# Pacing of the final batch's row scatters issued from GPSIMD in the middle stage

A Trainium2 kernel in raw Bass, reviewed for correctness before it was run.

## The reference

~~~python
import numpy as np
import jax
import jax.numpy as jnp
def _softmax(x, axis=-1):
    return jax.nn.softmax(x, axis=axis)
def _gelu(x):
    return jax.nn.gelu(x, approximate=True)
def _silu(x):
    return jax.nn.silu(x)
def _sigmoid(x):
    return jax.nn.sigmoid(x)
def _layernorm(x, axis=-1, eps=1e-05):
    m = jnp.mean(x, axis=axis, keepdims=True)
    v = jnp.var(x, axis=axis, keepdims=True)
    return (x - m) / jnp.sqrt(v + eps)
def _scatter_add(tgt, idx, src, axis=0):
    return tgt.at[idx].add(src)
def _segment_sum(src, seg, n):
    return jax.ops.segment_sum(src, seg, n)
kernel_name = 'mk_conv_attn_hybrid_d2_conv_nchw512_r4_80571e'
def setup_inputs(seed: int=0):
    np.random.seed(seed)
    _w = jnp.asarray
    def _rec_inputs():
        import jax
        import jax.numpy as jnp
        _gk = jax.random.key(seed)
        x = -0.0002928 + 1 * jax.random.normal(jax.random.fold_in(_gk, 1), (8, 128, 32, 32), jnp.float32)
        return x
    x = _rec_inputs()
    def _L0_conv_setup():
        import jax, jax.numpy as jnp
        import numpy as np
        NUM_HEADS = 8
        HEAD_DIM = 16
        SCALE = HEAD_DIM ** (-0.5)
        key = jax.random.key(seed)
        k_x, k_wp, k_bp, k_wo, k_bo = jax.random.split(key, 5)
        C = 128
        inner = NUM_HEADS * HEAD_DIM
        return {'x': jax.random.normal(k_x, (8, C, 32, 32), dtype=jnp.float32), 'w_proj': jax.random.normal(k_wp, (C, 3 * inner), dtype=jnp.float32) * C ** (-0.5), 'b_proj': jax.random.normal(k_bp, (3 * inner,), dtype=jnp.float32) * 0.02, 'w_out': jax.random.normal(k_wo, (inner, C), dtype=jnp.float32) * inner ** (-0.5), 'b_out': jax.random.normal(k_bo, (C,), dtype=jnp.float32) * 0.02}
    _L0_conv_all = _L0_conv_setup()
    _L0_conv_in = {k: v for k, v in _L0_conv_all.items() if k in ('w_proj', 'b_proj', 'w_out', 'b_out')}
    del _L0_conv_all
    def _L1_attn_setup():
        import jax, jax.numpy as jnp
        import numpy as np
        Q_THRESH = 0.25
        K_THRESH = 0.25
        V_THRESH = 0.3
        MASK_THRESH = 0.1
        NEG_INF = -1000000000.0
        def _spike(u, threshold):
            return (u >= threshold).astype(u.dtype)
        key = jax.random.key(seed)
        k1, k2, k3, k4 = jax.random.split(key, 4)
        B, L, D = (4, 1024, 128)
        x_seq = jax.random.normal(k1, (B, L, D), dtype=jnp.float32)
        Wq = jax.random.normal(k2, (D, D), dtype=jnp.float32) / np.sqrt(D)
        Wk = jax.random.normal(k3, (D, D), dtype=jnp.float32) / np.sqrt(D)
        Wv = jax.random.normal(k4, (D, D), dtype=jnp.float32) / np.sqrt(D)
        return {'x_seq': x_seq, 'Wq': Wq, 'Wk': Wk, 'Wv': Wv}
    _L1_attn_all = _L1_attn_setup()
    _L1_attn_in = {k: v for k, v in _L1_attn_all.items() if k in ('Wq', 'Wk', 'Wv')}
    del _L1_attn_all
    def _L1_ffn_setup():
        import jax, jax.numpy as jnp
        import numpy as np
        E, D, H = (8, 128, 512)
        B, N = (8, 128)
        key = jax.random.key(seed)
        ks = jax.random.split(key, 4)
        def init(k, shape, fan_in):
            return jax.random.normal(k, shape, jnp.float32) * (1.0 / np.sqrt(fan_in))
        return {'x': jax.random.normal(ks[0], (B, N, D), jnp.float32), 'Wr': init(ks[1], (D, E), D), 'br': jnp.zeros((E,), jnp.float32), 'W1': init(ks[2], (E, D, H), D), 'b1': jnp.zeros((E, H), jnp.float32), 'W2': init(ks[3], (E, H, D), H), 'b2': jnp.zeros((E, D), jnp.float32)}
    _L1_ffn_all = _L1_ffn_setup()
    _L1_ffn_in = {k: v for k, v in _L1_ffn_all.items() if k in ('Wr', 'br', 'W1', 'b1', 'W2', 'b2')}
    del _L1_ffn_all
    return {'x': x, 'L0_conv_w_proj': _L0_conv_in['w_proj'], 'L0_conv_b_proj': _L0_conv_in['b_proj'], 'L0_conv_w_out': _L0_conv_in['w_out'], 'L0_conv_b_out': _L0_conv_in['b_out'], 'L1_attn_Wq': _L1_attn_in['Wq'], 'L1_attn_Wk': _L1_attn_in['Wk'], 'L1_attn_Wv': _L1_attn_in['Wv'], 'L1_ffn_Wr': _L1_ffn_in['Wr'], 'L1_ffn_br': _L1_ffn_in['br'], 'L1_ffn_W1': _L1_ffn_in['W1'], 'L1_ffn_b1': _L1_ffn_in['b1'], 'L1_ffn_W2': _L1_ffn_in['W2'], 'L1_ffn_b2': _L1_ffn_in['b2']}
def reference(x, L0_conv_w_proj, L0_conv_b_proj, L0_conv_w_out, L0_conv_b_out, L1_attn_Wq, L1_attn_Wk, L1_attn_Wv, L1_ffn_Wr, L1_ffn_br, L1_ffn_W1, L1_ffn_b1, L1_ffn_W2, L1_ffn_b2):
    import jax
    import jax.numpy as jnp
    def _L0_conv_ref(x, w_proj, b_proj, w_out, b_out):
        import jax, jax.numpy as jnp
        import numpy as np
        NUM_HEADS = 8
        HEAD_DIM = 16
        SCALE = HEAD_DIM ** (-0.5)
        B, C, H, W = x.shape
        N = H * W
        tokens = x.reshape(B, C, N).transpose(0, 2, 1)
        qkv = (tokens @ w_proj + b_proj).reshape(B, N, NUM_HEADS, 3 * HEAD_DIM)
        q, k, v = jnp.split(qkv, 3, axis=-1)
        attn = jnp.einsum('bihd,bjhd->bijh', q, k) * SCALE
        attn = jax.nn.softmax(attn, axis=2)
        res = jnp.einsum('bijh,bjhd->bihd', attn, v).reshape(B, N, NUM_HEADS * HEAD_DIM)
        out = res @ w_out + b_out + tokens
        return out.transpose(0, 2, 1).reshape(B, C, H, W)
    def _L1_attn_ref(x_seq, Wq, Wk, Wv):
        import jax, jax.numpy as jnp
        import numpy as np
        Q_THRESH = 0.25
        K_THRESH = 0.25
        V_THRESH = 0.3
        MASK_THRESH = 0.1
        NEG_INF = -1000000000.0
        def _spike(u, threshold):
            return (u >= threshold).astype(u.dtype)
        B, L, D = x_seq.shape
        u_q = jnp.einsum('bld,ed->ble', x_seq, Wq)
        u_k = jnp.einsum('bld,ed->ble', x_seq, Wk)
        u_v = jnp.einsum('bld,ed->ble', x_seq, Wv)
        s_q = _spike(u_q, Q_THRESH)
        s_k = _spike(u_k, K_THRESH)
        s_v = _spike(u_v, V_THRESH)
        score = jnp.einsum('bld,bmd->blm', s_q, s_k)
        causal = jnp.triu(jnp.ones((L, L), dtype=bool), k=1)
        score = jnp.where(causal, NEG_INF, score)
        router_mask = (score > MASK_THRESH).astype(x_seq.dtype)
        out_spike = jnp.einsum('blm,bmd->bld', router_mask, s_v)
        return out_spike
    def _L1_ffn_ref(x, Wr, br, W1, b1, W2, b2):
        import jax, jax.numpy as jnp
        import numpy as np
        E, D, H = (8, 128, 512)
        B, N = (8, 128)
        b, n, d = x.shape
        xt = x.reshape(-1, d)
        route_prob = jax.nn.softmax(xt.astype(jnp.float32) @ Wr + br, axis=-1)
        routes = jnp.argmax(route_prob, axis=-1)
        p_max = jnp.max(route_prob, axis=-1)
        def expert_step(acc, inp):
            w1, bb1, w2, bb2, e = inp
            h = jax.nn.gelu(xt @ w1 + bb1, approximate=False)
            y = h @ w2 + bb2
            return (acc + y * (routes == e)[:, None].astype(y.dtype), None)
        out, _ = jax.lax.scan(expert_step, jnp.zeros_like(xt), (W1, b1, W2, b2, jnp.arange(E)))
        out = out * (p_max / jax.lax.stop_gradient(p_max))[:, None]
        return out.reshape(b, n, d)
    def _gn(v, G=32, eps=1e-05):
        B_, C_, H_, W_ = v.shape
        g = v.reshape(B_, G, C_ // G, H_, W_)
        m = jnp.mean(g, axis=(2, 3, 4), keepdims=True)
        s = jnp.var(g, axis=(2, 3, 4), keepdims=True)
        return ((g - m) / jnp.sqrt(s + eps)).reshape(v.shape)
    def _ln_c(v, eps=1e-06):
        m = jnp.mean(v, axis=1, keepdims=True)
        s = jnp.var(v, axis=1, keepdims=True)
        return (v - m) / jnp.sqrt(s + eps)
    def _ln_t(v, eps=1e-05):
        m = jnp.mean(v, axis=-1, keepdims=True)
        s = jnp.var(v, axis=-1, keepdims=True)
        return (v - m) / jnp.sqrt(s + eps)
    def _to_tokens(v):
        B_, C_, H_, W_ = v.shape
        return v.reshape(B_, C_, H_ * W_).transpose(0, 2, 1)
    def _from_tokens(t, like):
        B_, C_, H_, W_ = like.shape
        return t.transpose(0, 2, 1).reshape(B_, C_, H_, W_)
    x = _L0_conv_ref(x, L0_conv_w_proj, L0_conv_b_proj, L0_conv_w_out, L0_conv_b_out)
    t = _to_tokens(x)
    t = t + _L1_attn_ref(_ln_t(t), L1_attn_Wq, L1_attn_Wk, L1_attn_Wv)
    t = t + _L1_ffn_ref(_ln_t(t), L1_ffn_Wr, L1_ffn_br, L1_ffn_W1, L1_ffn_b1, L1_ffn_W2, L1_ffn_b2)
    x = _from_tokens(t, x)
    return x
_drawn_inputs = setup_inputs
def setup_inputs(seed=0):
    import zlib
    import numpy as np
    out = dict(_drawn_inputs(seed))
    spreads = {'L1_ffn_br': (0.0, 0.8), 'L1_ffn_b1': (0.0, 2.0), 'L1_ffn_b2': (0.0, 2.0)}
    factors = {'L1_ffn_Wr': 8.0, 'L1_ffn_W1': 8.0, 'L1_ffn_W2': 8.0}
    for name, (base, spread) in spreads.items():
        noise = np.random.default_rng([zlib.crc32(name.encode()), seed]).standard_normal(out[name].shape)
        drawn = base * np.exp(spread * noise) if base else spread * noise
        out[name] = jnp.asarray(drawn.astype(out[name].dtype))
    for name, factor in factors.items():
        out[name] = (out[name] * factor).astype(out[name].dtype)
    return out
~~~

## The kernel before

This version passed the check below.

Parts that the change does not touch are left out, as marked.

~~~python
import concourse.bass as bass
from concourse import mybir
from contextlib import ExitStack
F32 = mybir.dt.float32
BF16 = mybir.dt.bfloat16
I32 = mybir.dt.int32
U32 = mybir.dt.uint32
ALU = mybir.AluOpType
ACT = mybir.ActivationFunctionType
AX = mybir.AxisListType
B, C, N = 8, 128, 1024
HEADS, DH = 8, 16
G = 2
HG = HEADS // G
GROWS = HG * DH
P = 128
KT = N // P
HALF = N // 2
TILES = B * KT
QK_SCALE = DH ** -0.5
Q_THRESH, K_THRESH, V_THRESH, MASK_THRESH = 0.25, 0.25, 0.3, 0.1
LN_EPS = 1e-5
E, HID = 8, 512
HC = HID // P
PARTS = 3
RUN_A = (0, 0, 3)
RUNS_B = [(0, 1, 2), (0, 2, 1)]
A, BB = 0, 64
RUN_ROWS = DH * 3
MROWS = 2
STEPS = UNITS = B * G
QB = HG * KT // 2
STACK_BUFS, TWIN_BUFS = 3, 2
STACK_DMAS, TWIN_DMAS = 9, 6
LEAD_DMAS = 4
BLOCKS = 2 * KT
S_BANKS, M_BANKS = 4, 3
S_KINDS = ("score", "proj", "v", "bias", "back", "mturn", "out")
M_KINDS = ("max", "oturn")
PROBS = 4
COPY_AT = (KT, 0)
AHEAD_FIRST, AHEAD_MAX = 22, 26
OUTS = 4
ROUNDS = ((0, 4), (1, 5), (2, 0), (3, 1), (4, 2), (5, 3))
# ... lines 45 to 117 left out
ORDER = job_order()
USES = [use for job in ORDER for use in begun_by(job)]
S_USE = {use: n for n, use in enumerate(u for u in USES if u[0] in S_KINDS)}
M_USE = {use: n for n, use in enumerate(u for u in USES if u[0] in M_KINDS)}
# ... lines 122 to 130 left out
FILL = fill_counts()
# ... lines 132 to 144 left out
def attention_kernel(nc, sb, psum, sem, x, w_proj, b_proj, w_out, b_out, t_all, mv, ident, identb, parts_dram,
# ... lines 146 to 210 left out
    N_CONST = 4
    PARTS_DMAS = 2 * G
    PUT_DMAS = (2, 3, 2)
# ... lines 214 to 227 left out
    RUNS_AT_A = [(A, *RUN_A)]
    RUNS_AT_B = [(BB, *RUNS_B[0]), (BB + 2 * DH, *RUNS_B[1])]
    RUNS_TWIN = [(0, *RUNS_B[0]), (2 * DH, *RUNS_B[1])]
# ... lines 231 to 691 left out
RING = 7
MASKS = [(m, lo, min(lo + HALF, N)) for m in range(KT) for lo in range((m + 1) * P, N, HALF)]
SCORES = [("mask", i) for i in range(4)] + [("diag", 0)] + [("mask", i) for i in range(4, 7)] + [("diag", 1)]
SCORES += [("mask", i) for i in range(7, len(MASKS))]
ROW = C + 1
REGION = (TILES + 1) * P
SLOTS = TILES + E - 1
FILLERS = E + SLOTS - TILES
# ... lines 700 to 718 left out
    if r >= 1:
        jobs += [("turn2", r - 1, j) for j in range(2)]
    if 0 <= r < B:
        jobs.append(("count", r, 1))
    if r >= 1:
        jobs.append(("logit", r - 1, None))
    if r == B:
        jobs.append(("sum", r - 1, None))
    return jobs
STAGE = [("turn", 0, j) for j in range(2)]
STAGE += [job for r in range(-1, B + 1) for job in round_jobs(r)]
IN_RING = [job for job in STAGE if job[0] not in ("logit", "sum")]
PLACE = {job: n for n, job in enumerate(IN_RING)}
def taker(job):
    return "dve" if job[0] in ("spike", "spike_v", "diag", "count") else "act"
def taken_counts():
    done, counts = {"act": 0, "dve": 0}, {}
    for job in IN_RING:
        done[taker(job)] += 1
        counts[job] = done[taker(job)]
    return counts
TAKEN = taken_counts()
def paces(r):
    jobs = [job for job in round_jobs(r) if job in PLACE]
    return [jobs[k * len(jobs) // KT] for k in range(KT)]
POOL_Z, DVE_Z2 = 4, 4
def scalar_z(b):
    return (KT - POOL_Z) * (b == 2) + (KT * (b - 1) - POOL_Z) * (b > 2)
def middle_stage(nc, sb, psum, sem, w_raw, s_raw, wr, br, t_all, z_all, mv, var1, rstd1, power, z,
                 ident, rows_in, tails, p_max, gain, slot_expert,
                  slot_start, slot_row, tail_row, s_sent, s_tail, s_table, load_weights):
    w_t = sb("w_t", [P, 3, C], F32)
    w_r = sb("w_r", [P, E], F32)
    b_r = sb("b_r", [1, KT, E], F32)
    one_row = sb("one_row", [1, P], F32)
    shift1 = sb("shift1", [P, TILES], F32)
    stats = sb("stats", [P, KT, 6], F32)
    mv2 = sb("mv2", [P, TILES, 2], F32)
    var2 = sb("var2", [P, TILES], F32)
    rstd2 = sb("rstd2", [P, TILES], F32)
    shift2 = sb("shift2", [P, TILES], F32)
    zt = [sb(f"zt{i}", [P, N], F32) for i in range(2)]
    zt2 = [sb(f"zt2_{i}", [P, N], F32) for i in range(2)]
    spikes = [[sb(f"spikes{i}{s}", [P, N], BF16) for s in range(2)] for i in range(2)]
    spikes_v = [sb(f"spikes_v{i}", [P, KT, C], BF16) for i in range(2)]
    diag = [sb(f"diag{i}", [P, KT, P], BF16) for i in range(2)]
    mask = [sb(f"mask{i}", [P, KT, N], BF16) for i in range(2)]
    causal = sb("causal", [P, P], BF16)
    before = sb("before", [P, P], BF16)
    ones = sb("ones", [P, P], BF16)
    rank = sb("rank", [P, E], F32)
    chosen = [sb(f"chosen{i}", [P, KT + 1, E], BF16) for i in range(2)]
    logit = sb("logit", [P, KT, E], F32)
    prob = sb("prob", [P, KT, E], F32)
    work = sb("work", [P, KT, E], F32)
    place = sb("place", [P, KT, E], F32)
    above = sb("above", [P, KT, E], F32)
    own = sb("own", [P, KT, E], F32)
    col = [sb(f"col{i}", [P, KT], F32) for i in range(5)]
    run = [sb(f"run{i}", [P, E], F32) for i in range(2)]
    pos = sb("pos", [P, TILES], U32)
    region = sb("region", [P, E], F32)
    n_e = sb("n_e", [P, E], I32)
    tiles_i = sb("tiles_i", [P, E], I32)
    tiles_e = sb("tiles_e", [P, E], F32)
    end_e = sb("end_e", [P, E], F32)
    gap_e = sb("gap_e", [P, E], F32)
    ones_e = sb("ones_e", [P, E], F32)
    slot_no = sb("slot_no", [P, SLOTS], F32)
    slot_f = sb("slot_f", [P, SLOTS], F32)
    past = sb("past", [P, SLOTS, E], F32)
    bank = [psum(f"bank{i}", [P, HALF], F32) for i in range(RING)]
    ps_small = psum("ps_small", [P, HALF], F32)
    ps_logit = ps_small[:, 0:KT * E]
    ps_sum = ps_small[:, KT * E:(2 * KT + 1) * E]
    s_w = sem("m_w")
    s_c = sem("m_c")
    s_cut = sem("m_cut")
    s_wt = sem("m_wt")
    s_wc = sem("m_wc")
    s_var1 = sem("m_var1")
    s_rstd1 = sem("m_rstd1")
    s_shift1 = sem("m_shift1")
    s_za = sem("m_za")
    s_zp = sem("m_zp")
    s_fill = sem("m_fill")
    s_taken = {"act": sem("m_act"), "dve": sem("m_dve")}
    s_stat = sem("m_stat")
    s_aggr = sem("m_aggr")
    s_var2 = sem("m_var2")
    s_rstd2 = sem("m_rstd2")
    s_shift2 = sem("m_shift2")
    s_z2d = sem("m_z2d")
    s_z2a = sem("m_z2a")
    s_logit = sem("m_logit")
    s_less = sem("m_less")
    s_exp = sem("m_exp")
    s_chosen = sem("m_chosen")
    s_sum = sem("m_sum")
    s_pos = sem("m_pos")
    s_v = sem("m_v")
    N_CONST = 11
    LAST = slice((B - 1) * KT, B * KT)
    def wait_filled(eng, job):
        eng.wait_ge(s_fill, PLACE[job] + 1)
    def wait_taken(eng, job):
        eng.wait_ge(s_taken[taker(job)], TAKEN[job])
    def bank_of(job):
        return bank[PLACE[job] % RING]
    def sync(sp):
        sp.dma_start(w_r[:, :], wr).then_inc(s_w, 16)
        sp.dma_start(b_r[:, :, :], br.unsqueeze(0).unsqueeze(0).broadcast_to([1, KT, E])).then_inc(s_w, 16)
        load_weights(sp)
        sp.wait_ge(s_cut, 4)
        sp.dma_start(rows_in[E * REGION:E * REGION + (FILLERS - E) * P, :].rearrange("(i p) c -> p i c", p=P),
                     tails[:, E:FILLERS, :]).then_inc(s_tail, 16)
        for e in range(E):
            sp.wait_ge(s_pos, B + 1)
            row = sp.value_load(tail_row[0:1, e:e + 1], min_val=0, max_val=E * REGION - P)
            sp.dma_start(rows_in[bass.ds(row, P), :], tails[:, e, :]).then_inc(s_tail, 16)
    def gpsimd(pool):
        def fill(ap, value):
            pool.memset(ap, value).then_inc(s_c, 1)
        def count_up(ap, pattern, base, channel):
            pool.iota(ap, pattern, base=base, channel_multiplier=channel,
                      allow_small_or_imprecise_dtypes=True).then_inc(s_c, 1)
        fill(causal[:, :], 1.0)
        fill(before[:, :], 1.0)
        fill(one_row[:, :], 1.0)
        pool.wait_ge(s_c, 3)
        pool.affine_select(out=causal[:, :], in_=causal[:, :], compare_op=ALU.is_ge, fill=0.0, base=0,
                           pattern=[[1, P]], channel_multiplier=-1).then_inc(s_cut, 1)
        pool.affine_select(out=before[:, :], in_=before[:, :], compare_op=ALU.is_gt, fill=0.0, base=0,
                           pattern=[[1, P]], channel_multiplier=-1).then_inc(s_cut, 1)
        def z_of(b):
            wait_filled(pool, ("turn", b - 2, 0))
            for k in range(POOL_Z):
                t = b * KT + k
                pool.tensor_scalar(z[b % 2][:, k, :], t_all[:, t, :], mv[:, t:t + 1, 0], rstd1[:, t:t + 1],
                                   ALU.subtract, ALU.mult).then_inc(s_zp, 1)
        def scatter(b, k):
            t = b * KT + k
            if k == 0:
                pool.wait_ge(s_pos, b + 1)
                pool.wait_ge(s_z2d, (b + 1) * DVE_Z2)
                pool.wait_ge(s_z2a, (b + 1) * (KT - DVE_Z2))
            pool.indirect_dma_start(rows_in, bass.IndirectOffsetOnAxis(ap=pos[:, t:t + 1], axis=0),
                                    z_all[:, t, :], None).then_inc(s_sent, 16)
        def inverse_root(b):
            cols = slice(b * KT, (b + 1) * KT)
            pool.wait_ge(s_var2, b + 1)
            pool.tensor_tensor(rstd2[:, cols], var2[:, cols], power[:, cols], ALU.pow).then_inc(s_rstd2, 1)
        pool.wait_ge(s_var1, 1)
        pool.tensor_tensor(rstd1[:, LAST], var1[:, LAST], power[:, LAST], ALU.pow).then_inc(s_rstd1, 1)
        z_of(2)
        fill(ones[:, :], 1.0)
        fill(ones_e[:, :], 1.0)
        for i in range(2):
            fill(chosen[i][:, KT, :], 0.0)
        count_up(rank[:, :], [[-1, E]], E, 0)
        count_up(region[:, :], [[REGION, E]], 0, 0)
        count_up(slot_no[:, :], [[1, SLOTS]], 0, 0)
        count_up(z_all[:, :, C].bitcast(I32).rearrange("p (n q) -> p n q", q=KT), [[N, B], [1, KT]], 0, KT)
        pool.memset(tails[:, :, :], 0.0).then_inc(s_cut, 1)
        pool.wait_ge(s_cut, 3)
        pool.iota(tails[:, :, C].bitcast(I32), [[P, FILLERS]], base=B * N, channel_multiplier=1,
                  allow_small_or_imprecise_dtypes=True).then_inc(s_cut, 1)
        pool.wait_ge(s_c, N_CONST)
        for r in range(1, B):
            for k, job in enumerate(paces(r)):
                if k == 2:
                    inverse_root(r - 1)
                if k < 4 and r >= 3:
                    wait_filled(pool, job)
                    scatter(r - 3, k + 4)
                if k >= 4 and r >= 2:
                    wait_filled(pool, job)
                    scatter(r - 2, k - 4)
        wait_filled(pool, ("count", B - 1, 1))
        scatter(B - 3, 4)
        pool.wait_ge(s_chosen, B - 1)
        scatter(B - 3, 5)
        inverse_root(B - 1)
        scatter(B - 3, 6)
        scatter(B - 3, 7)
        wait_filled(pool, ("turn2", B - 1, 0))
        scatter(B - 2, 0)
        wait_filled(pool, ("turn2", B - 1, 1))
        scatter(B - 2, 1)
        wait_taken(pool, ("turn2", B - 1, 1))
        scatter(B - 2, 2)
        scatter(B - 2, 3)
        pool.wait_ge(s_logit, B)
        scatter(B - 2, 4)
        pool.wait_ge(s_exp, B)
        scatter(B - 2, 5)
        pool.wait_ge(s_chosen, B)
        scatter(B - 2, 6)
        scatter(B - 2, 7)
        for k in range(KT):
            scatter(B - 1, k)
    def tensor(pe):
        def weights():
            pe.wait_ge(s_raw, 48)
            for n in range(3):
                mm = pe.transpose(bank[RING - 1][:, n * C:(n + 1) * C], w_raw[:, n, :], ident[:, :])
            mm.then_inc(s_wt, 1)
            pe.wait_ge(s_wc, 1)
        def free_bank(job):
            n = PLACE[job]
            if n >= RING:
                wait_taken(pe, IN_RING[n - RING])
            return bank_of(job)
        def turn(job):
            _, b, j = job
            if b == 2 and j == 0:
                pe.wait_ge(s_zp, POOL_Z)
            elif b >= 2:
                pe.wait_ge(s_za, scalar_z(b) - 4 * (1 - j))
            out = free_bank(job)
            for q in range(4):
                mm = pe.transpose(out[:, q * P:(q + 1) * P], z[b % 2][:, j * 4 + q, :], ident[:, :])
            mm.then_inc(s_fill, 1)
        def turn2(job):
            _, b, j = job
            pe.wait_ge((s_z2d, s_z2a)[j], (b + 1) * 4)
            out = free_bank(job)
            for q in range(4):
                mm = pe.transpose(out[:, q * P:(q + 1) * P], z_all[:, b * KT + j * 4 + q, 0:C], ident[:, :])
            mm.then_inc(s_fill, 1)
        def spike(job):
            _, b, (s, half) = job
            wait_taken(pe, ("turn", b, half))
            out = free_bank(job)
            pe.matmul(out[:, :], w_t[:, s, :], zt[b % 2][:, half * HALF:(half + 1) * HALF],
                      start=True, stop=True).then_inc(s_fill, 1)
        def spike_v(job):
            _, b, j = job
            out = free_bank(job)
            for q in range(4):
                tok = j * 4 + q
                mm = pe.matmul(out[:, q * C:(q + 1) * C], zt[b % 2][:, tok * P:(tok + 1) * P], w_t[:, 2, :],
                               start=True, stop=True)
            mm.then_inc(s_fill, 1)
        def score(job):
            _, b, i = job
            m, lo, hi = MASKS[i]
            if i == 0:
                for s in range(2):
                    for half in range(2):
                        wait_taken(pe, ("spike", b, (s, half)))
            out = free_bank(job)
            pe.matmul(out[:, 0:hi - lo], spikes[b % 2][1][:, m * P:(m + 1) * P], spikes[b % 2][0][:, lo:hi],
                      start=True, stop=True).then_inc(s_fill, 1)
        def on_diagonal(job):
            _, b, j = job
            if j == 0:
                for s in range(2):
                    for half in range(2):
                        wait_taken(pe, ("spike", b, (s, half)))
            out = free_bank(job)
            for q in range(4):
                cols = slice((j * 4 + q) * P, (j * 4 + q + 1) * P)
                mm = pe.matmul(out[:, q * P:(q + 1) * P], spikes[b % 2][1][:, cols], spikes[b % 2][0][:, cols],
                               start=True, stop=True)
            mm.then_inc(s_fill, 1)
        def count(job):
            _, b, j = job
            wait_taken(pe, ("diag", b, j))
            wait_taken(pe, ("mask", b, (4, len(MASKS) - 1)[j]))
            wait_taken(pe, ("spike_v", b, j))
            out = free_bank(job)
            for q in range(4):
                l = j * 4 + q
                for m in range(l + 1):
                    keys = diag[b % 2][:, l, :] if m == l else mask[b % 2][:, m, l * P:(l + 1) * P]
                    mm = pe.matmul(out[:, q * C:(q + 1) * C], keys, spikes_v[b % 2][:, m, :],
                                   start=(m == 0), stop=(m == l))
            mm.then_inc(s_fill, 1)
        def logits(b):
            if b:
                pe.wait_ge(s_less, b)
                pe.wait_ge(s_pos, b)
            out = ps_logit
            pe.matmul(out[:, :], one_row[:, :], b_r[:, :, :].rearrange("o k e -> o (k e)"), start=True, stop=False)
            for j in range(2):
                wait_taken(pe, ("turn2", b, j))
            for k in range(KT):
                mm = pe.matmul(out[:, k * E:(k + 1) * E], zt2[b % 2][:, k * P:(k + 1) * P], w_r[:, :],
                               start=False, stop=(k == KT - 1))
            mm.then_inc(s_logit, 1)
        def sums(b):
            pe.wait_ge(s_chosen, b + 1)
            if b:
                pe.wait_ge(s_pos, b)
            flat = chosen[b % 2][:, :, :].rearrange("p t e -> p (t e)")
            out = ps_sum
            pe.matmul(out[:, :], before[:, :], flat, start=True, stop=False)
            for d in range(1, KT + 1):
                mm = pe.matmul(out[:, d * E:(KT + 1) * E], ones[:, :], flat[:, 0:(KT + 1 - d) * E],
                               start=False, stop=(d == KT))
            mm.then_inc(s_sum, 1)
        do = {"turn": turn, "turn2": turn2, "spike": spike, "spike_v": spike_v, "mask": score, "diag": on_diagonal, "count": count}
        for job in STAGE:
            kind, b, _ = job
            if kind == "logit":
                if b == 0:
                    pe.wait_ge(s_w, 32)
                    pe.wait_ge(s_c, 3)
                logits(b)
            elif kind == "sum":
                if b == 0:
                    pe.wait_ge(s_c, N_CONST)
                    pe.wait_ge(s_cut, 2)
                sums(b)
            else:
                do[kind](job)
                if job == ("turn", 0, 1):
                    weights()
    def scalar(act):
        def turned(job, to, last):
            _, b, j = job
            wait_filled(act, job)
            if b >= 2:
                last(b - 2)
            act.activation(to[b % 2][:, j * HALF:(j + 1) * HALF], bank_of(job)[:, :],
                           ACT.Copy).then_inc(s_taken["act"], 1)
        def masked(job):
            _, b, i = job
            m, lo, hi = MASKS[i]
            if b >= 2 and i == 0:
                for j in range(2):
                    wait_filled(act, ("count", b - 2, j))
            wait_filled(act, job)
            act.activation(mask[b % 2][:, m, lo:hi], bank_of(job)[:, 0:hi - lo],
                           ACT.Sign).then_inc(s_taken["act"], 1)
        def z_of(b, k):
            t = b * KT + k
            act.activation(z[b % 2][:, k, :], t_all[:, t, :], ACT.Identity, bias=shift1[:, t:t + 1],
                           scale=rstd1[:, t:t + 1]).then_inc(s_za, 1)
        def z2_of(b):
            act.wait_ge(s_shift2, b + 1)
            for t in range(b * KT + DVE_Z2, (b + 1) * KT):
                act.activation(z_all[:, t, 0:C], t_all[:, t, :], ACT.Identity, bias=shift2[:, t:t + 1],
                               scale=rstd2[:, t:t + 1]).then_inc(s_z2a, 1)
        def exp(b):
            act.wait_ge(s_less, b + 1)
            act.activation(prob[:, :, :], logit[:, :, :], ACT.Exp).then_inc(s_exp, 1)
        def weights():
            act.wait_ge(s_wt, 1)
            act.activation(w_t[:, :, :], bank[RING - 1][:, 0:3 * C].rearrange("p (n c) -> p n c", n=3),
                           ACT.Copy).then_inc(s_wc, 1)
        for job in STAGE:
            kind, b, args = job
            if kind == "mask":
                masked(job)
                if b + 3 < B and args < KT:
                    if args == 0:
                        wait_filled(act, ("turn", b + 1, 1))
                        if b + 3 == B - 1:
                            act.wait_ge(s_shift1, 2)
                    z_of(b + 3, args)
                if b and args == len(MASKS) - 1:
                    z2_of(b - 1)
            elif kind == "turn":
                turned(job, zt, lambda back: wait_filled(act, ("spike_v", back, 1)))
                if job == ("turn", 0, 1):
                    weights()
                    act.wait_ge(s_shift1, 1)
                    for k in range(POOL_Z, KT):
                        z_of(2, k)
            elif kind == "turn2":
                if job == ("turn2", B - 1, 0):
                    z2_of(b)
                turned(job, zt2, lambda back: act.wait_ge(s_logit, back + 1))
            elif kind == "logit":
                exp(b)
    def vector(dve):
        steps = [0]
        def step(instruction, beside=lambda: None):
            steps[0] += 1
            instruction.then_inc(s_v, 1)
            beside()
            dve.wait_ge(s_v, steps[0])
        def over_e(column):
            return column.unsqueeze(2).broadcast_to([P, KT, E])
        def over_t(row):
            return row.unsqueeze(1).broadcast_to([P, KT, E])
        def taken(instruction):
            instruction.then_inc(s_taken["dve"], 1)
        def spiked(job):
            _, b, (s, half) = job
            if b >= 2 and s == 0 and half == 0:
                wait_filled(dve, ("mask", b - 2, len(MASKS) - 1))
                wait_filled(dve, ("diag", b - 2, 1))
            wait_filled(dve, job)
            taken(dve.tensor_scalar(spikes[b % 2][s][:, half * HALF:(half + 1) * HALF], bank_of(job)[:, :],
                                    (Q_THRESH, K_THRESH)[s], None, ALU.is_ge))
        def spiked_v(job):
            _, b, j = job
            if b >= 2:
# ... lines 1120 to 1260 left out
def expert_stage(nc, sb, sem, bank, zt2, all_taken, weights, s_ew, s_sent, s_tail, s_table, s_told, ident, slot_expert, slot_start,
# ... lines 1262 to 1264 left out
    X_RING, Y_RING = 8, 4
# ... lines 1266 to 1280 left out
    GROUP = 24
# ... lines 1282 to 1285 left out
    def sync(sp):
        regs = [sp.alloc_register(f"row{k}") for k in range(GROUP)]
        sp.wait_ge(s_table, 2)
        for s0, n in groups():
            sp.load(regs[0:n], slot_row[0:1, s0:s0 + n])
            row = [sp.snap(regs[j], min_val=0, max_val=E * REGION + (FILLERS - E - 1) * P) for j in range(n)]
            if s0 == 0:
                sp.wait_ge(s_sent, 16 * TILES)
                sp.wait_ge(s_tail, 16 * (E + 1))
            for j in range(n):
# ... lines 1296 to 1391 left out
def result_stage(nc, sb, sem, bank, zt, all_up, z_all, t_all, gain, ident, rows_tok, s_told, out):
    RINGS, Y_RING = 4, 4
    ps = bank[0:RINGS]
    LOADS = [(0, KT // 2), (KT // 2, KT // 2)] + [(b * KT, KT) for b in range(1, B)]
# ... lines 1396 to 1446 left out
def build(nc, x, w_proj, b_proj, w_out, b_out, wq, wk, wv, wr, br, w1, b1, w2, b2, out):
    rows_in = nc.dram_tensor("rows_in", [E * REGION + (FILLERS - E) * P, ROW], F32).ap()
    rows_tok = nc.dram_tensor("rows_tok", [B * N + FILLERS * P, C], F32).ap()
    parts_dram = nc.dram_tensor("parts_dram", [2, 2, G, 3, GROWS, N], BF16).ap()
    def allocators(ctx):
        return (lambda n, s, d: ctx.enter_context(nc.sbuf_tensor(n, s, d)),
                lambda n, s, d: ctx.enter_context(nc.psum_tensor(n, s, d)),
                lambda n: ctx.enter_context(nc.semaphore(n)))
    with ExitStack() as top:
# ... lines 1456 to 1496 left out
        s_ew = sem("e_w")
        s_sent = sem("e_sent")
        s_tail = sem("e_tail")
        s_table = sem("e_table")
# ... lines 1501 to 1507 left out
        with ExitStack() as ctx:
            sb, psum, sem = allocators(ctx)
            middle, bank, zt, zt2, all_taken = middle_stage(nc, sb, psum, sem, w_raw, s_raw, wr, br, t_all, z_all, mv_a,
                                                   var1, rstd1, power, z, ident,
                                                   rows_in, tails, p_max, gain, slot_expert, slot_start, slot_row, tail_row,
                                                   s_sent, s_tail, s_table, load_weights)
            expert, all_up = expert_stage(nc, sb, sem, bank, zt2, all_taken, (w1_sb, b1_sb, w2_sb, b2_sb), s_ew, s_sent, s_tail,
                                          s_table, s_told, ident, slot_expert, slot_start, slot_row, rows_in, rows_tok)
            result = result_stage(nc, sb, sem, bank, zt, all_up, z_all, t_all, gain, ident, rows_tok, s_told, out)
# ... lines 1517 to 1541 left out
_INS = ['x', 'L0_conv_w_proj', 'L0_conv_b_proj', 'L0_conv_w_out', 'L0_conv_b_out', 'L1_attn_Wq', 'L1_attn_Wk',
        'L1_attn_Wv', 'L1_ffn_Wr', 'L1_ffn_br', 'L1_ffn_W1', 'L1_ffn_b1', 'L1_ffn_W2', 'L1_ffn_b2']
def kernel(**inputs):
# ... lines 1545 to 1549 left out
    for name in _INS:
# ... lines 1551 to 1554 left out
        args.append(nc.dram_tensor(f"in_{name}", a.shape, mybir.dt.from_np(a.dtype), kind="ExternalInput").ap())
    args.append(nc.dram_tensor("out_0", (B, C, N), F32, kind="ExternalOutput").ap())
# ... lines 1557 to 1560 left out
~~~

## The change

The middle stage scatters normalised token rows to their expert regions in DRAM, one indirect DMA per 128-token tile, all issued from GPSIMD and counted on `s_sent`. The change paces the last batch: GPSIMD lets the earlier scatters land before it issues the first four tiles, and lets those four land before it issues the other four. This limits how many indirect DMAs are outstanding near the end of the stage. The data that moves and the expert stage's total wait stay the same.

~~~diff
--- before.py
+++ after.py
@@ -915,8 +915,10 @@
         pool.wait_ge(s_chosen, B)
         scatter(B - 2, 6)
         scatter(B - 2, 7)
         for k in range(KT):
+            if k % 4 == 0:
+                pool.wait_ge(s_sent, 16 * ((B - 1) * KT + k))
             scatter(B - 1, k)
     def tensor(pe):
         def weights():
             pe.wait_ge(s_raw, 48)
~~~

## The check

The check is the build for the chip, then a run in the instruction-level simulator with its race detector on. The run must end, and the outputs must be finite and agree with the reference within bounds. The ways it can end:

A. it passes
B. a data race: two accesses to the same memory (SBUF, PSUM or DRAM) that nothing orders, a PSUM bank conflict among them
C. a semaphore race: a wait that different increments can meet, or an increment or clear that is not ordered with a wait and can change what the wait sees
D. deadlock or hang: instructions wait on each other for ever, whether the build finds the cycle, the simulator stops, or the run times out
E. NaN or inf turns up in an output or on the way
F. wrong values: finite, but they differ from the reference by more than the check allows
G. a read of memory that was never written or still holds another tile's data, or an access out of bounds
H. the build refuses the kernel: no space, an operand or instruction that the hardware rules do not allow, or a check of the builder such as low-precision accumulation
I. the chip stops the program with an error

## The review, before the run

The change adds two waits on GPSIMD, at k = 0 and k = 4 of `for k in range(KT)`. No buffer, index, shape or arithmetic changes. The risks are an unreachable threshold, a wait that different increments can meet, a dependency cycle, and interference with the other user of `s_sent`.

**Threshold against increments issued (least trusted place).** `s_sent` rises only in `scatter`, by 16 per `indirect_dma_start`. With B = 8 and KT = 8, a scatter missing from the software pipeline would hang GPSIMD at the new wait, so the count must be exact.
- Branch `k < 4 and r >= 3` runs for r = 3..7 and issues `scatter(r - 3, k + 4)`: batches 0..4, tiles 4..7, which is 20.
- Branch `k >= 4 and r >= 2` runs for r = 2..7 and issues `scatter(r - 2, k - 4)`: batches 0..5, tiles 0..3, which is 24. `paces(r)` returns exactly KT entries, so k covers 0..7.
- After the loop, `scatter(B - 3, 4..7)` adds batch 5's last 4, and `scatter(B - 2, 0..7)` adds batch 6's 8.
- The total is 20 + 24 + 4 + 8 = 56.

At k = 0 the wait is 16 * (7 * 8 + 0) = 896 = 16 * 56. At k = 4 four more have been issued, and the wait is 16 * 60 = 960. Both are reachable.

**Ambiguous waits.** Each threshold equals the whole amount issued so far, so it is met only when every earlier DMA has posted its full 16. The Trainium skill's DMA page warns that a later DMA's partial increments can satisfy a wait meant for an earlier one. That cannot happen here, because GPSIMD issues the next scatter only after the wait passes. No clear of `s_sent` appears in the shown code.

**The other reader of `s_sent`.** The expert stage waits `sp.wait_ge(s_sent, 16 * TILES)`, which is 1024 for 64 scatters. The change adds no increment, so this stays exact and is still reached once tiles 60..63 land. The new values lie below one already in use.

**Cycles.** The 56 scatters behind the first wait have already been issued, their semaphore waits passed. Their completion needs no further instruction from any engine. The four behind the second wait have passed `s_pos`, `s_z2d` and `s_z2a` for batch 7 inside `scatter` at k = 0. Those signals come from Vector and Scalar. GPSIMD's last arithmetic supply to them is `inverse_root(B - 1)`, issued well before the new wait, so neither engine needs anything held behind it. The tail DMAs on SP wait for `s_cut` and `s_pos`, and GPSIMD's `s_cut` increments come at the start.

**Buffers in flight.** `pos[:, t:t + 1]` and `z_all[:, t, :]` are indexed by global tile, so batches do not reuse each other's slots in these reads. The existing waits at k = 0 of batch 7 still cover its tiles 0..7. The new wait precedes them and replaces none. Later consumers of `rows_in` still wait for 1024. Extra waits can only add ordering, so no new DRAM or SBUF race arises.

**Build rules.** `wait_ge` on GPSIMD is used throughout this function. Several consecutive waits before an indirect DMA already occur in `scatter`. No new register, tile, bank or semaphore is needed.

**Numerics and uninitialised reads.** These are unchanged: the same rows reach the same addresses, merely later. PSUM is not involved. The cost is exposed DMA completion latency at two points, which affects time only.

The omitted vector and later-stage lines are unchanged. A hidden increment of `s_sent` would already weaken the expert stage's exact wait, and it could not make the new thresholds unreachable.

Chances: A 96%, B 0.5%, C 1%, D 1.5%, E 0.1%, F 0.3%, G 0.2%, H 0.3%, I 0.1%.

Forecast: A

## The result

The version passed the check. It also gave the right result on a Trainium2 chip.

## An earlier try

An earlier version of this change failed with a semaphore race:

~~~text
SemaphoreRace: Pool (I-16613) waits for semaphore $152 e_sent >= 880, which can be met by Pool (I-16364) (incremented it to 16), Pool (I-16368) (incremented it to 32), Pool (I-16372) (incremented it to 48), Pool (I-16376) (incremented it to 64), Pool (I-16380) (incremented it to 80), Pool (I-16384) (incremented it to 96), Pool (I-16390) (incremented it to 112), Pool (I-16394) (incremented it to 128), Pool (I-16401) (incremented it to 144), Pool (I-16405) (incremented it to 160), Pool (I-16409) (incremented it to 176), Pool (I-16413) (incremented it to 192), Pool (I-16417) (incremented it to 208), Pool (I-16421) (incremented it to 224), Pool (I-16427) (incremented it to 240), Pool (I-16431) (incremented it to 256), Pool (I-16438) (incremented it to 272), Pool (I-16442) (incremented it to 288), Pool (I-16446) (incremented it to 304), Pool (I-16450) (incremented it to 320), Pool (I-16454) (incremented it to 336), Pool (I-16458) (incremented it to 352), Pool (I-16464) (incremented it to 368), Pool (I-16468) (incremented it to 384), Pool (I-16475) (incremented it to 400), Pool (I-16479) (incremented it to 416), Pool (I-16483) (incremented it to 432), Pool (I-16487) (incremented it to 448), Pool (I-16491) (incremented it to 464), Pool (I-16495) (incremented it to 480), Pool (I-16501) ( [cut]
~~~

From that version to this one:

~~~diff
--- before.py
+++ after.py
@@ -910,20 +910,20 @@
         scatter(B - 2, 3)
         pool.wait_ge(s_logit, B)
         scatter(B - 2, 4)
         pool.wait_ge(s_exp, B)
         scatter(B - 2, 5)
         pool.wait_ge(s_chosen, B)
         scatter(B - 2, 6)
         scatter(B - 2, 7)
         for k in range(KT):
-            if k in (0, 3, 6):
-                pool.wait_ge(s_sent, 16 * ((B - 1) * KT + k - 1))
+            if k % 4 == 0:
+                pool.wait_ge(s_sent, 16 * ((B - 1) * KT + k))
             scatter(B - 1, k)
     def tensor(pe):
         def weights():
             pe.wait_ge(s_raw, 48)
             for n in range(3):
                 mm = pe.transpose(bank[RING - 1][:, n * C:(n + 1) * C], w_raw[:, n, :], ident[:, :])
             mm.then_inc(s_wt, 1)
             pe.wait_ge(s_wc, 1)
         def free_bank(job):
~~~

## Why

**What the two waits need.** A wait on a semaphore that many DMAs raise shows that all of them have landed if every DMA issued so far must have finished for the value to be reached. `scatter` raises `s_sent` by 16 for each `indirect_dma_start`, and GPSIMD issues all the scatters, so the count can be read off in code order.

- `if k < 4 and r >= 3:` issues 5 × 4 = 20 scatters, for r = 3 to 7.
- `if k >= 4 and r >= 2:` issues 6 × 4 = 24, for r = 2 to 7.
- After that loop come four calls for batch `B - 3` and eight for batch `B - 2`.

That makes 56 before the last loop. At k = 0, `pool.wait_ge(s_sent, 16 * ((B - 1) * KT + k))` asks for 16 × 56 = 896, which is everything issued. At k = 4 four more have been issued, and it asks for 16 × 60 = 960, again everything. The next scatter stands behind the wait on the same engine, so it cannot add to the count early.

**The earlier try decides the point.** It had `16 * ((B - 1) * KT + k - 1)` at k in (0, 3, 6). At k = 0 that is 16 × 55 = 880 with 56 issued, and the tool names exactly "e_sent >= 880". Any one of the 56 DMAs could still be outstanding, so which increments meet the wait is open. The message therefore begins its list with the scatter that raised the count to 16.

By the same count, k = 3 would ask for 928 with 59 issued, and k = 6 for 976 with 62 issued. Both are one DMA short as well, but the printed message shows only the first. The repair made the threshold equal to the number issued. Moving the pacing points from 0, 3, 6 to 0 and 4 was not by itself what cured it.

**Slips close by.**
- A threshold one scatter higher, 912 at k = 0, could never be reached, because the scatter that would raise the count comes later in GPSIMD's own code (not run).
- Placing the wait after `scatter(B - 1, k)` with the same number would leave 57 issued against 896, the earlier fault again (not run).

**The other reader.** In the expert stage, `sp.wait_ge(s_sent, 16 * TILES)` asks for 1024, which is all 64 scatters. The change adds no increment, so that wait stays exact. In the shown code it stands, with the wait on `s_tail`, before the loop `for j in range(n):`, whose body is left out. The new waits guard no data; they only space out the DMAs.

**No cycle.** In GPSIMD's code order, `inverse_root(B - 1)` comes before batch 7's loop, so Vector and Scalar get their last GPSIMD arithmetic before the new waits. After the first wait this function's GPSIMD code holds only the last eight scatters and the waits before them, and SP needs the scatters' signal. The 56 DMAs that GPSIMD waits for are already issued. At k = 4, the waits on `s_pos`, `s_z2d` and `s_z2a` were already passed at k = 0.

**What the evidence does not settle.** The earlier try shows an ambiguous wait. It does not show whether its values would have been wrong, since only the race is printed. Nothing shown says whether the pacing gains or costs time.

## On a chip

This version also gave the right result on a Trainium2 chip, so the pass is backed by a run there. That DMA completions arriving in another order do no harm rests on the code's exact counts and on the Trainium skill's DMA page ("DMA: Bandwidth & Descriptors"), which says that only the full increment means all data has landed. The effect of the two waits on run time is shown nowhere.

## The review in hindsight

The forecast was right. The deciding step was the count of 56 scatters before the last loop, followed by "Each threshold equals the whole amount issued so far, so it is met only when every earlier DMA has posted its full 16." The earlier try confirms that this was the property to check: one scatter less in the threshold, 880 instead of 896, gave the semaphore race.

One argument stops a step short. On left-out lines the review says that a hidden increment of `s_sent` "would already weaken the expert stage's exact wait" and "could not make the new thresholds unreachable". The second half closes the hang. The first half bears on the other risk, that an extra increment makes 896 and 960 ambiguous, which is the failure the earlier try had. The review does not add the fact that completes it: the version before passed the check with the wait for 1024. The passing run closes that point too.

The review's count names a scatter missing from the pipeline as its risk. Its paragraph on ambiguous waits uses the same sum for the other direction, a threshold below the number issued.

## What to carry to other kernels

When a wait is added on a semaphore that several DMAs in flight share, all issued by the waiting engine as here, count the DMAs on it issued before the wait and check that the threshold is 16 times exactly that number, where each raises it by 16 and nothing clears it. With one DMA less it can be open which of them is missing, and the race detector refused that here although the wait guards no data. Check also that the next DMA on that semaphore cannot add to the count early, as here, where it is issued behind the wait, and that the change leaves later waits on the same semaphore exact, as it does the wait for 1024 here.
